# A change to a kernel

A Trainium2 kernel in raw Bass. Each change is traced through the code before it is run; then its result is given, and at the end why.

## The inputs

From the reference program:

~~~python
kernel_name = 'mk_flamingo_gated_d1_seqx_r2_9f6bb4'
~~~

The reference program's inputs, by name, type and shape:

~~~text
x: float32 [2, 2048, 512]
ctx_1024: float32 [2, 154, 512]
g_xattn: float32 [1]
g_ffn: float32 [1]
L0_xattn_wq: float32 [512, 1024]
L0_xattn_wk: float32 [512, 1024]
L0_xattn_wv: float32 [512, 1024]
L0_xattn_wo: float32 [1024, 512]
L0_xattn_bo: float32 [512]
L0_xattn_w1: float32 [512, 2048]
L0_xattn_b1: float32 [2048]
L0_xattn_w2: float32 [2048, 512]
L0_xattn_b2: float32 [512]
L0_xattn_ln1_g: float32 [512]
L0_xattn_ln1_b: float32 [512]
L0_xattn_ln2_g: float32 [512]
L0_xattn_ln2_b: float32 [512]
L0_ffn_Wg: float32 [8, 512]
L0_ffn_W1: float32 [8, 512, 2048]
L0_ffn_b1: float32 [8, 2048]
L0_ffn_W2: float32 [8, 2048, 512]
L0_ffn_b2: float32 [8, 512]
~~~

## The kernel

This version passes the check below. Parts that the changes do not touch are left out, as marked.

~~~python
from contextlib import ExitStack
import concourse.bass as bass
from concourse import mybir
F32 = mybir.dt.float32
F16 = mybir.dt.float16
I32 = mybir.dt.int32
U32 = mybir.dt.uint32
ALU = mybir.AluOpType
ACT = mybir.ActivationFunctionType
AX = mybir.AxisListType.X
P = 128
RSQRT_MAGIC = 1597463007.0
# ... lines 13 to 41 left out
PHASES = DENSE + len(ITEMS)
GROUPS = 8
STEPS = 8
AUX = {"A", "B", "C", "D", "E", "F", "G", "L", "pt", "k", "tt", "cp", "M"}
AUX_ACT = {"A", "B", "C", "D", "E", "G"}
START = (0, 6, 11, 16)
ROUTE = (11, 17, 22, 28)
FRONT = ("m0 m1 D0 E0 A1 N2 W0 W1 W2 W3 B1 W4 W5 W6 W7 C1 r0 r1 F0 D1 E1 A2 N3 u0 f0 Q2 B2 C2 F1 G0 D2 E2 A3 m2 f1 Q3 B3 C3 F2 G1 "
         "D3 E3 m3 f2 w0 W8 W9 F3 G2 w1 f3 W10 W11 W12 W13 W14 W15 G3 n0 w2 w3 w4 w5 a0 r2 r3")
def prologue_schedule():
    out = [("P", i) for i in range(4)] + [("t", i) for i in range(3)] + [("P", i) for i in range(4, 8)]
    out += [("c", 0), ("K", 0)] + [("P", i) for i in range(8, 12)]
    out += [("K", 1), ("V", 0), ("X", 0), ("V", 1), ("K", 2), ("V", 2)]
    out += [("A", 0, 0), ("N", 0, 1), ("Q", 0, 1), ("B", 0, 0), ("C", 0, 0)]
    for e in FRONT.split():
        if e[0] in "mWw":
            out.append((e[0], int(e[1:])))
        elif e[0] in "rua":
            out.append((e[0], 1, int(e[1:])))
        elif e[0] == "n":
            out += [("N", 1, int(e[1:])), ("Q", 1, int(e[1:]))]
        else:
            out.append((e[0], 0, int(e[1:])))
    return out
def turn_tiles(i):
    return [2 * (i % 2), 2 * (i % 2) + 1] if i < HALVES else [0, 1, 2, 3]
def conversions():
    order, at, use = [], {}, {}
    def group(e, m, home, used, g, up, down=None):
        order.append((e, m, home))
        for half, slot in enumerate((up, up if down is None else down)):
            at.setdefault((g + slot // SLOTS, slot % SLOTS), []).append((len(order) - 1, half))
        for i in used:
            use[DENSE + i, m] = len(order) - 1
    g = DENSE - 1
    for n, (e, m) in enumerate(((1, 0), (1, 1), (0, 0), (0, 1), (0, 2), (1, 2), (0, 3), (1, 3), (0, 4), (0, 5), (0, 6))):
        group(e, m, ("r", m) if e else ("w", m), (1,) if e else (0, 4), g, (1, 3, 5, 8, 12, 14, 17, 19, 21, 25, 29)[n])
    g = DENSE
    group(0, 7, ("w", 7), (0, 4), g, 10, 13)
    group(1, 4, ("x", 0), (1,), g, 15, 17)
    group(1, 5, ("z", 0), (1,), g, 20, 21)
    group(1, 6, ("q", 0), (1,), g, 32, 33)
    g = DENSE + 1
    group(1, 7, ("r", 0), (1,), g, 4, 8)
    group(2, 0, ("r", 1), (2,), g, 10, 14)
    group(2, 1, ("r", 2), (2,), g, 18, 20)
    group(2, 2, ("r", 3), (2,), g, 24, 28)
    group(2, 3, ("z", 0), (2, 3), g, 36)
    g = DENSE + 2
    group(2, 4, ("r", 0), (2, 3), g, 6, 8)
    group(2, 5, ("r", 1), (2, 3), g, 12)
    group(2, 6, ("r", 2), (2, 3), g, 18)
    group(2, 7, ("r", 3), (2, 3), g, 21, 22)
    g = DENSE + 3
    for n in range(3):
        group(2, n, ("r", n), (3,), g, (5, 10, 14)[n], (8, 12, 16)[n])
    for m, home in enumerate((("r", 3), ("z", 0), ("r", 0), ("r", 1), ("r", 2), ("w", 0), ("w", 1), ("w", 2))):
        group(1, m, home, (5,), g, (18, 22, 26, 33, 37, 41, 45, 49)[m], (20, 24, 28, 35, 39, 43, 47, 51)[m])
    homes = [("w", m) for m in range(GROUPS)] + [("r", k) for k in range(MW_RING)]
    for n in range(GROUPS * (len(ITEMS) - HALVES)):
        i, m = HALVES + n // GROUPS, n % GROUPS
        group(ITEMS[i][0], m, homes[(n + 3) % len(homes)], (i,), DENSE + i - 1, 24 + 4 * m)
    return order, at, use
def group_order(g):
    return [4, 5, 6, 7, 3, 0, 1, 2] if g == DENSE + 3 else list(range(GROUPS))
def phase_events(g):
    at = [[] for _ in range(SLOTS)]
    def put(p, *events):
        at[p] += events
    def lists(e, b, p):
        for n in range(4):
            put(p + n, ("O", e, b, n))
        put(p + 6, ("M", e, b))
    if g == DENSE - 1:
        put(3, ("th", 0))
        put(6, ("tt", 0))
        put(8, ("cp", 0))
    if 1 <= g < DENSE:
        for j in range(4):
            put(j, ("Y", g - 1, j))
# ... lines 122 to 127 stand in the diff
    if 1 <= g < DENSE:
        put(5, ("y", g - 1))
    if g == HALF_DENSE + 1:
        put(1, ("s1", 0), ("ex", 0), ("s2", 0), ("px", 0))
        for n in range(4):
            put((5, 10, 16, 22)[n], ("pt", 0, n))
    for k, (h, c, d) in enumerate(((5, 24, 27), (5, 28, 31), (6, 1, 5), (6, 6, 11), (6, 12, 16), (6, 17, 22), (6, 23, 26), (6, 27, 30))):
        if g == h:
            put(c, ("kc", 0, k))
            put(d, ("k", 0, k))
    if g + 1 < DENSE:
        for j in range(4):
            b = START[j]
            for off, name in ((2, "B"), (2, "C"), ((4, 3, 3, 4)[j], "d"), ((8, 7, 7, 8)[j], "F"), ((11, 10, 10, 11)[j], "g")):
                if j == 0 and off == 4:
                    put(START[1] - 3, ("N", g + 1, 1), ("Q", g + 1, 1))
                put(b + off, (name, g + 1, j))
                if j in (1, 2) and off == 3:
                    put(b + off, ("N", g + 1, j + 1), ("Q", g + 1, j + 1))
            if j == 0 and g:
                put(1, ("Q", g + 1, 0))
    if g + 1 < DENSE:
        put(11, ("a", g + 1, 2))
        put(16, ("a", g + 1, 3))
    if g + 2 < DENSE:
        for j in range(4):
            put((11, 16, 21, 27)[j], ("r", g + 2, j))
        put(20, ("u", g + 2, 0))
        put(26, ("N", g + 2, 0))
        put(29, ("a", g + 2, 0))
    if g < DENSE - 1:
        put(7, ("u", g + 1, 1))
    if g == DENSE - 1:
        lists(0, 0, 9)
        lists(1, 0, 14)
        lists(2, 0, 20)
        put(15, ("gather", 0))
        put(20, ("gather", 1))
        for n, p in enumerate((23, 24, 27, 28)):
            put(p, ("T", n // 2, n))
    if g == DENSE:
        for j in range(4):
            put(j, ("Y", 7, j))
        put(4, ("y", 7))
        for j in range(4):
# ... lines 173 to 178 stand in the diff
            put(23 + n, ("pt", 1, n))
    for k in range(STEPS):
        for s, name in (((26, 34, 39, 44, 49, 54, 59, 66)[k], "kc"), ((30, 38, 43, 48, 53, 58, 63, 70)[k], "k")):
            if g == DENSE + s // SLOTS:
                put(s % SLOTS, (name, 1, k))
    i = g - DENSE
    if i == 1:
        put(0, ("gather", 2))
        put(22, ("T", 2, 0))
        put(24, ("T", 2, 1))
    if i == 2:
        put(7, ("th", 1))
        put(8, ("tt", 1))
        put(11, ("cp", 1))
        lists(2, 1, 14)
        put(20, ("gather", 3))
        put(27, ("T", 3, 2))
        put(28, ("T", 3, 3))
        lists(0, 1, 24)
    if i == 3:
        lists(1, 1, 0)
        put(0, ("gather", 4))
        put(6, ("gather", 5))
        put(12, ("T", 4, 0))
        put(14, ("T", 4, 1))
    if i == 4:
        lists(3, 0, 0)
        lists(3, 1, 8)
        put(15, ("gather", 6))
        put(18, ("T", 5, 2))
        put(20, ("T", 5, 3))
    if i == 5:
        for q in range(4):
            put(10 + 4 * q, ("T", 6, q))
        lists(4, 0, 0)
        lists(4, 1, 8)
    if i >= HALVES:
        if i + 1 < len(ITEMS):
            put(0, ("gather", i + 1))
            for q in range(4):
                put(13 + 3 * q, ("T", i + 1, q))
        if i + 2 < len(ITEMS):
            for b in range(2):
                lists(ITEMS[i + 2][0], b, 15 + 9 * b)
    if i >= 0:
        put(26, ("pre", i))
    for p in range(SLOTS):
        put(p, *[("v", *n) for n in CONV_AT.get((g, p), [])])
    return at
CONV, CONV_AT, CONV_USE = conversions()
def build(nc, t):
    x_d, ctx_d = t["x"], t["ctx_1024"]
    B, S, D = x_d.shape
    CTX = ctx_d.shape[1]
    INNER = t["L0_xattn_wq"].shape[1]
    MLP = t["L0_xattn_w1"].shape[1]
    E = t["L0_ffn_Wg"].shape[0]
    K = D // P
    CT = INNER // P
    FT = MLP // P
    HD = 64
    NT = B * S // P
    TB = S // P
    CHUNKS = NT // 4
    HALF = CHUNKS // 2
    TOPK = 256
    REST = CTX - P
    assert (D, INNER, MLP, E, B, CHUNKS, 4 * FT * 2) == (512, 1024, 2048, 8, 2, DENSE, 128)
    x_rows = x_d.rearrange("b s d -> (b s) d")
    out_rows = t["out"].rearrange("b s d -> (b s) d")
    z_rows = [nc.dram_tensor(f"z_scratch{b}", (S, 2 * D), F16, kind="Internal").ap() for b in range(B)]
    wp_rows = nc.dram_tensor("wp_scratch", (P, 8192), F16, kind="Internal").ap()
    W1_d, W2_d = t["L0_ffn_W1"], t["L0_ffn_W2"]
    PRO = prologue_schedule()
    PLAN = [phase_events(g) for g in range(PHASES)]
    def walk():
        for g in range(PHASES):
            for p in range(SLOTS):
                yield from PLAN[g][p]
    AUX_ORDER = [e for e in PRO if e[0] in AUX] + [e for e in walk() if e[0] in AUX]
    U = {e: n for n, e in enumerate(AUX_ORDER)}
    A = {e: n for n, e in enumerate(e for e in AUX_ORDER if e[0] in AUX_ACT)}
    PRO_BANK = {"A": ("ph", 0), "G": ("ph", 0), "F": ("ph", 1), "B": ("pa", 0), "C": ("pa", 1), "D": ("py", 2), "E": ("py", 3)}
    LISTS = [e for e in walk() if e[0] == "M"]
    LIST_AT = {e[1:]: n for n, e in enumerate(LISTS)}
    for c in range(CHUNKS):
        for j in range(4):
            assert U["C", c, j] == U["B", c, j] + 1
# ... lines 267 to 299 left out
    with ExitStack() as ctx:
# ... lines 301 to 344 left out
        def two(c, j):
            return j % 2 if c == CHUNKS - 1 else 0
        def z_slot(c, j):
            return (z[:, 0, :], sq[:, :])[two(c, j)]
        def z_parts(c, j):
            if c == CHUNKS - 1 and j > 1:
                return QREG[:, (j - 2) * D:(j - 1) * D].bitcast(F16)
            return (z[:, 1, :], xn[:, :])[two(c, j)].bitcast(F16)
        def zT_slot(c, j):
            turned = zT[:, :, :].rearrange("p k n -> p (k n)").bitcast(F16).rearrange("p (h k n) -> p h k n", h=2, k=K)
            return (turned, xT[:, :, :, :])[two(c, j)]
# ... lines 356 to 362 left out
        rows = sb("rows", [P, 6, D])
# ... lines 364 to 392 left out
        enough = sb("enough", [P, 2], F16)
        count = sb("count", [P, 1])
# ... lines 395 to 416 left out
        py = ctx.enter_context(nc.psum_tensor("py", [P, 4, 512], F32))
        ph = ctx.enter_context(nc.psum_tensor("ph", [P, 2, 512], F32))
        pa = ctx.enter_context(nc.psum_tensor("pa", [P, 2, 512], F32))
        def bank_for(e):
# ... lines 421 to 423 left out
            return pa[:, U[e] % 2, :]
# ... lines 425 to 456 left out
        pe_aux = sem("pe_aux")
# ... lines 458 to 463 left out
        z_hi, z_lo = sem("z_high"), sem("z_split")
        s_zT = [sem(f"z_turned{j}") for j in range(2)]
# ... lines 466 to 476 left out
        s_zst = [sem(f"z_stored{j}") for j in range(2)]
# ... lines 478 to 556 left out
        for name, *i in PRO:
            es = {"c": [("c", n) for n in range(3)], "K": [("K", i[0], h) for h in range(2)],
                  "V": [("V", i[0], h) for h in range(2)]}.get(name, [(name, *i)])
            for e in es:
                if e in KV or e in U:
                    at = ("py", kv_at(e)) if e in KV else PRO_BANK[name]
                    BEFORE[e] = user.get(at)
                    user[at] = e
        KV_ACT = {e: n for n, e in enumerate(e for e in kv_list() if e[0] in ("t", "K", "W"))}
        def row0(c, j):
            return c * (4 * P) + j * P
        def b1m_of(e, f):
            return b1m[:, e * FT + f:e * FT + f + 1]
        def f_of(g, s):
            return 2 * group_order(g)[s // 2] + s % 2
        block = ctx.enter_context(nc.Block())
        @block.sync
        def _(sp):
            def load_piece(i):
                if i >= RAW_RING:
                    sp.wait_ge(raw_lo, i - RAW_RING + 1)
                sp.dma_start(raw_view(i), pieces[i][0]).then_inc(s_raw[i % RAW_RING], 16)
            def load_x(c, j):
                if c:
                    sp.wait_ge(x_used, 4 * c + j - 3)
                sp.dma_start(xin[:, j, :], x_rows[row0(c, j):row0(c, j) + P, :]).then_inc(s_x[j], 16)
            def load_dense(i):
                at = dense_at(i)
                if at >= DENSE_RING:
                    sp.wait_ge(pe_kv, KV["W", CT + at - DENSE_RING] + 1)
                elif i >= DENSE_RING:
                    sp.wait_ge(dn_lo, max(k for k in range(i) if dense_at(k) == at) + 1)
                else:
                    sp.wait_ge(kv_done, KV["t", i] + 1 if i < 3 else KV["c", 2] + 1)
                sp.dma_start(dense_view(i), dense[i][0]).then_inc(s_dn[at], 16)
            def load_group(n):
                e, m, _ = CONV[n]
                if n == 0:
                    sp.wait_ge(tk_cnt, STEPS)
                elif n == 1:
                    for s in (s_xT, s_qT, s_nT):
                        sp.wait_ge(s, 16 * 4 * (CHUNKS - 1))
                else:
                    sp.wait_ge(mw_lo, 2 * n - 2)
                w1s = W1_d[e, :, m * 2 * P:(m + 1) * 2 * P].rearrange("(k p) n -> p k n", p=P)
                w2s = W2_d[e, m * 2 * P:(m + 1) * 2 * P, :].rearrange("(f p) n -> p f n", p=P)
                sp.dma_start(raw_up(n), w1s).then_inc(s_mw[0][n % 2], 16)
                sp.dma_start(raw_down(n), w2s).then_inc(s_mw[1][n % 2], 16)
            for b in range(B):
                sp.dma_start(ctx_t[b], ctx_d[b, 0:P, :]).then_inc(s_ctx, 16)
            sp.wait_ge(s_ctxz, 1)
            for b in range(B):
                sp.dma_start(ctx_t[2][32 * b:32 * b + REST, :], ctx_d[b, P:CTX, :]).then_inc(s_ctx, 16)
            rest = []
            for i, w in enumerate((t["L0_xattn_ln1_g"], t["L0_xattn_ln1_b"], t["L0_xattn_ln2_g"],
                                   t["L0_xattn_ln2_b"], t["L0_xattn_bo"], t["L0_xattn_b2"])):
                rest.append((rows[:, i, :], w.partition_broadcast(P)))
            for i, w in enumerate((t["g_xattn"], t["g_ffn"])):
                rest.append((gate[:, i:i + 1], w.partition_broadcast(P)))
            rest.append((b1raw[:, 0, :], t["L0_ffn_b1"].rearrange("e (f p) -> (e f) p", p=P)))
            rest.append((b1raw[0:FT, 1, :], t["L0_xattn_b1"].rearrange("(f p) -> f p", p=P)))
            rest.append((wgraw, t["L0_ffn_Wg"]))
            for dst, src in rest[:2]:
                sp.dma_start(dst, src).then_inc(s_ln1, 16)
            for name, *i in PRO:
                if name == "P":
                    load_piece(i[0])
                if (name, i[0]) == ("P", 3):
                    for dst, src in rest[2:]:
                        sp.dma_start(dst, src).then_inc(s_const, 16)
                if (name, i[0]) == ("P", 7):
                    for j in range(4):
                        load_x(0, j)
            sp.wait_ge(raw_lo, Q_PIECES)
            sp.dma_start(wo_raw, t["L0_xattn_wo"].rearrange("(c p) n -> p c n", p=P)).then_inc(s_wo, 16)
            for i in range(DENSE_RING):
                load_dense(i)
            sp.wait_ge(pe_kv, KV["V", 2, 1] + 1)
            sp.dma_start(xs, x_rows[4 * P:8 * P, :].rearrange("(j p) n -> p j n", p=P)).then_inc(s_xs, 16)
            for j in range(4):
                load_x(1, j)
                if j == 2:
                    load_dense(DENSE_RING)
            def store_xa(c):
# ... lines 641 to 661 stand in the diff
                else:
                    sp.wait_ge(xh_ready, 4 * CHUNKS)
                e = ITEMS[i][0]
                sp.dma_start(mb2[i % 2], t["L0_ffn_b2"][e:e + 1, :].broadcast_to([P, D])).then_inc(s_mb2[i % 2], 16)
            def turn_x(c, j):
                n, before = 4 * (c - 1) + j, 4 * c + j - 1
                sp.wait_ge(x_lo, n + 1)
                sp.wait_ge(pe_aux, U["C", before // 4, before % 4] + 1)
                sp.dma_start_transpose(out=xT[:, :, :, :].rearrange("p h k n -> p (h k) n"), in_=x_parts).then_inc(s_xT, 16)
            def turn_q(c, j):
                n, before = 4 * (c - 1) + j, 4 * c + j - 1
                sp.wait_ge(q_lo, n + 1)
                sp.wait_ge(pe_aux, U["F", before // 4, before % 4] + 1)
                sp.dma_start_transpose(out=qT[:, :, :, :].rearrange("p h c n -> p (h c) n"), in_=q_parts).then_inc(s_qT, 16)
            def both_parts(buf):
                return ARENA[:, buf * 4096 + 2048:buf * 4096 + 4096].bitcast(F16).rearrange("p (k n) -> p k n", k=2 * K)
            def turn_xn(c, j):
                sp.wait_ge(n_lo, 4 * (c - 1) + j + 1)
                if c == 1 and j == 0:
                    sp.wait_ge(dn_lo, max(i for i in range(FILL, FILL + CT) if dense_at(i) >= DENSE_RING + 4) + 1)
                if c >= 2:
                    sp.wait_ge(h_ready, FT * (c - 1))
                sp.dma_start_transpose(out=both_parts(c % 2)[:, :, j * P:(j + 1) * P], in_=n_parts).then_inc(s_nT, 16)
            def turn_tokens(i, q):
                buf, at = x_half(DENSE + i)
                at += P * turn_tiles(i).index(q)
                sp.wait_ge(s_g[q], GATHERED[i, q])
                readers = [g for g in range(DENSE + i) if x_half(g)[0] == buf and 0 <= at - x_half(g)[1] < tokens(g)]
                sp.wait_ge(h_ready, FT * (readers[-1] + 1))
                if i == 2:
                    sp.wait_ge(s2_done, GROUP_END[AT_HOME["x"][0]])
                sp.dma_start_transpose(out=both_parts(buf)[:, :, at:at + P], in_=zg[:, q, :]).then_inc(s_tT[q], 16)
            first, ends = slice(4096, 5120), (slice(0, 4096), slice(5120, 8192))
            sp.wait_ge(kv_done, KV["W", CT + 1] + 1)
            sp.dma_start(wp_rows[:, first], WP1[:, first]).then_inc(s_wst[0], 16)
            for i in (DENSE_RING + 1, FILL, FILL + 1, DENSE_RING + 2, DENSE_RING + 3):
                load_dense(i)
            turn_x(1, 0)
            sp.wait_ge(kv_done, KV["W", B * CT - 1] + 1)
            for part in ends:
                sp.dma_start(wp_rows[:, part], WP1[:, part]).then_inc(s_wst[1], 16)
            for i in range(FILL + 2, FILL + CT):
                load_dense(i)
            for g in range(PHASES):
                if 1 <= g <= DENSE:
                    store_xa(g - 1)
                if g >= DENSE:
                    load_b2(g - DENSE)
                for p in range(SLOTS):
                    if g == 0 and p == 3:
                        for i in range(FILL + CT, FILL + CT + DENSE_RING):
                            load_dense(i)
# ... lines 714 to 726 stand in the diff
                            turn_q(*i)
                        if name == "g":
                            turn_xn(*i)
                        if name == "T":
                            turn_tokens(*i)
                        if name == "F" and i[0] + 1 < CHUNKS:
                            load_x(i[0] + 1, i[1])
                        if name == "v" and i[1] == 1 and i[0] + 2 < len(CONV):
                            load_group(i[0] + 2)
                if g == HALF - 2:
                    sp.wait_ge(s_wst[0], 16)
                    sp.wait_ge(s_wst[1], 32)
                    sp.wait_ge(pe_aux, U["F", HALF - 1, 3] + 1)
                    sp.dma_start(WQP[:, 8192:16384], wp_rows).then_inc(s_wld, 16)
                if g == DENSE - 2:
                    load_group(0)
                    load_group(1)
            for q in range(4):
                sp.wait_ge(s_sc[q], 16 * SCATTERED[len(ITEMS)][q])
        @block.gpsimd
        def _(pool):
            ch = Chain(pool, s_poolc)
            pool.memset(ctx_t[2], 0.0).then_inc(s_ctxz, 1)
            ch(pool.memset(ident[:, :], 0.0))
            ch(pool.memset(ones16[:, :], 1.0))
            ch(pool.iota(tile_id[:, :], pattern=[[P, TB]], base=0, channel_multiplier=1,
                         allow_small_or_imprecise_dtypes=True))
            ch(pool.memset(below16[:, :], 1.0))
            pool.iota(iota16[:, :], pattern=[[1, TOPK]], base=0, channel_multiplier=0,
                      allow_small_or_imprecise_dtypes=True).then_inc(s_pool0, 1)
            ch.wait()
            pool.affine_select(out=ident[:, :], in_=ident[:, :], compare_op=ALU.not_equal, fill=1.0,
                               base=0, pattern=[[-1, P]], channel_multiplier=1).then_inc(s_pool0, 1)
            pool.affine_select(out=below16[:, :], in_=below16[:, :], compare_op=ALU.is_gt, fill=0.0,
                               base=0, pattern=[[1, P]], channel_multiplier=-1).then_inc(s_pool0, 1)
            pool.iota(bits[:, 3:4], pattern=[[0, 1]], base=0, channel_multiplier=1,
                      allow_small_or_imprecise_dtypes=True).then_inc(s_pool0, 1)
            pool.iota(xh[:, 0:P].bitcast(I32), pattern=[[1, P]], base=P, channel_multiplier=-1,
                      allow_small_or_imprecise_dtypes=True).then_inc(s_pool0, 1)
            for i in (2, 3):
                pool.memset(vctx[i], 0.0).then_inc(s_pool0, 1)
            pool.wait_ge(s_crow, 1)
            for i in range(3):
                pool.wait_ge(ctx_norm, i + 1)
                ch(pool.tensor_tensor(ctx_t[i], ctx_t[i], g1r, ALU.mult))
                ch.wait()
                pool.tensor_tensor(ctx_t[i], ctx_t[i], b1r, ALU.add).then_inc(ctx_aff, 1)
            def norm_affine(c, j):
                pool.wait_ge(normed, 4 * c + j + 1)
                ch(pool.tensor_tensor(xh, xh, g1r, ALU.mult))
                ch.wait()
                pool.tensor_tensor(xh, xh, b1r, ALU.add).then_inc(xh_ready, 1)
            def add_bo(c, j):
                pool.wait_ge(q_made, 4 * c + j + 1)
                pool.tensor_tensor(qb[:, j % 2, :], qb[:, j % 2, :], bor, ALU.add).then_inc(qb_ready, 1)
            def x1_affine(c, j):
                a = acc[c % 2][:, j, :]
                pool.wait_ge(x_used, 4 * c + j + 1)
                pool.tensor_tensor(a, a, tb2r, ALU.add).then_inc(acc_ready, 1)
                pool.wait_ge(xn_norm, 4 * c + j + 1)
                ch(pool.tensor_tensor(xn[:, :], xn[:, :], g2r, ALU.mult))
                ch.wait()
                pool.tensor_tensor(xn[:, :], xn[:, :], b2r, ALU.add).then_inc(xn_ready, 1)
            def widen(b):
                pool.wait_ge(tk_prob, b + 1)
                if b:
                    pool.wait_ge(xn_ready, 4 * CHUNKS)
                else:
                    pool.wait_ge(s_wst[0], 16)
                    pool.wait_ge(s_wst[1], 32)
                for n in range(4):
                    pool.tensor_copy(rep[b][:, 512 * n:512 * n + 512].rearrange("p (t c e) -> p t c e", t=4, c=P // E),
                                     prob_of(b)[:, 4 * n:4 * n + 4, :].unsqueeze(2).broadcast_to([P, 4, P // E, E])
                                     ).then_inc(tk_wide, 1)
            def gather(i):
                e, of = ITEMS[i]
                pool.wait_ge(tk_ids, max(LIST_AT[e, b] for b in of) + 1)
                for s in range(2):
                    pool.wait_ge(s_zst[s], 32 * (HALF if of == (0,) else CHUNKS))
                for n, q in enumerate(turn_tiles(i)):
                    if i < 2:
                        pool.wait_ge(x_used, 4 * CHUNKS)
# ... lines 809 to 812 left out
                    pool.indirect_dma_start(
                        out=zg[:, q, :], out_offset=None, in_=z_rows[at // 2][:, :],
                        in_offset=bass.IndirectOffsetOnAxis(ap=ids[:, e, at:at + 1], axis=0),
                        bounds_check=S - 1, oob_is_err=False).then_inc(s_g[q], 16)
            def scatter(i):
                e, of = ITEMS[i]
                if i == 0:
                    for j in range(4):
                        for k in range(2):
                            pool.wait_ge(s_out[k][j], 16 * HALF)
# ... lines 823 to 827 left out
                    pool.wait_ge(y_evac, EVAC[DENSE + i, y_banks(DENSE + i)[n]])
                    pool.indirect_dma_start(
                        out=out_rows[:, :], out_offset=bass.IndirectOffsetOnAxis(ap=rows_out[:, e, at:at + 1], axis=0),
                        in_=y, in_offset=None, bounds_check=B * S - 1, oob_is_err=True,
                        compute_op=ALU.add).then_inc(s_sc[q], 16)
            def gated_bias(i):
                a, h = staging(i)
                pool.wait_ge(s_mb2[i % 2], 16 * (i // 2 + 1))
                if i < 4 and h == 0:
                    for k in range(4):
                        pool.wait_ge(s_out[a][k], 16 * HALF)
                elif i >= 4:
                    for k in range(4):
                        pool.wait_ge(s_sc[k], 16 * SCATTERED[i - 1][k])
                e, of = ITEMS[i]
                pool.wait_ge(tk_ids, max(LIST_AT[e, b] for b in of) + 1)
                for n, y in enumerate(out_tiles(i)):
                    at = 2 * of[0] + n
                    pool.tensor_tensor(y, mb2[i % 2], gsb[:, e, at:at + 1].broadcast_to([P, D]), ALU.mult).then_inc(pre_done, 1)
            def event(name, *i):
                if name == "N":
                    norm_affine(*i)
                elif name == "pre":
                    gated_bias(*i)
                elif name == "Q":
                    add_bo(*i)
                elif name == ("F" if i[0] else "f"):
                    x1_affine(*i)
                elif name == "gather":
                    gather(*i)
                elif name == "px":
                    widen(*i)
            pool.wait_ge(s_crow, 2)
            norm_affine(0, 0)
            add_bo(0, 0)
            pool.wait_ge(pe_kv, KV["V", 2, 1] + 1)
            pool.memset(mT[:, :, :, :].rearrange("p b c n -> p (b c n)"), 0.0).then_inc(s_mz, 1)
            for e in PRO:
                if e[0] in ("N", "Q", "f") and e not in (("N", 0, 0), ("Q", 0, 0)):
                    event(*e)
            for g in range(PHASES):
                for p in range(SLOTS):
                    for e in PLAN[g][p]:
                        event(*e)
                if g >= DENSE:
                    scatter(g - DENSE)
                ch.reset()
        @block.scalar
        def _(act):
            def piece_hi(i):
                act.wait_ge(s_raw[i % RAW_RING], 16 * (i // RAW_RING + 1))
                dst = pieces[i][1][0]
                act.activation(dst, raw_view(i), ACT.Copy, scale=WS).then_inc(raw_hi, 1)
            def dense_hi(i):
                act.wait_ge(s_dn[dense_at(i)], dense_turn(i))
                act.activation(dense[i][1][0], dense_view(i), ACT.Copy, scale=WS).then_inc(dn_hi, 1)
            def kv_piece(name, i):
                if name == "t":
                    act.wait_ge(pe_kv, KV[name, i] + 1)
                    act.activation(knT[:, 0, :, i * P:(i + 1) * P],
                                   py[:, kv_at((name, i)), :].rearrange("p (k n) -> p k n", k=K),
                                   ACT.Copy).then_inc(act_kv, 1)
                elif name == "K":
                    for h in range(2):
                        act.wait_ge(pe_kv, KV[name, i, h] + 1)
                        if i or h:
                            act.wait_ge(kv_sq, 2 * i + h)
                        act.activation(xn[:, :], py[:, KV[name, i, h] % 4, :], ACT.Square).then_inc(act_kv, 1)
                elif name == "W":
                    act.wait_ge(pe_kv, KV[name, i] + 1)
                    act.activation(wp[i // CT][0][:, i % CT, :], py[:, kv_at((name, i)), :], ACT.Copy,
                                   scale=WS).then_inc(act_kv, 1)
            def aux_hi(e, dst, scale=1.0):
                src = bank_for(e)
                act.wait_ge(pe_aux, U[e] + 1)
                if len(dst.shape) == 3:
                    src = src.rearrange("p (k n) -> p k n", k=dst.shape[1])
                act.activation(dst, src, ACT.Copy, scale=scale).then_inc(act_aux, 1)
            def square(e, n):
                act.wait_ge(pe_aux, U[e] + 1)
# ... lines 908 to 916 stand in the diff
                elif name in ("D", "E"):
                    h = int(name == "E")
                    aux_hi(e, qT[:, 0, 4 * h:4 * h + 4, :])
                elif name == "G":
                    aux_hi(e, xnT[i[0] % 2][0][:, :, i[1] * P:(i[1] + 1) * P])
                elif name == "a":
                    n = 4 * i[0] + i[1] - 4
                    act.wait_ge(xh_ready, n + 5)
                    act.wait_ge(s_xT if n else s_wst[0], 16 * max(n, 1))
                    act.activation(x_parts[:, 0:D], xh, ACT.Copy).then_inc(x_hi, 1)
                elif name == "d":
                    n = 4 * i[0] + i[1] - 4
                    act.wait_ge(aux_done, U["C", *i] + 1)
                    act.wait_ge(s_qT if n else s_wst[1], 16 * (n or 2))
                    act.activation(q_parts[:, 0:INNER], QREG[:, 0:INNER], ACT.Copy).then_inc(q_hi, 1)
                elif name == "g":
                    n = 4 * i[0] + i[1] - 4
                    act.wait_ge(xn_ready, n + 5)
                    act.wait_ge(s_nT if n else s_wst[1], 16 * (n or 2))
                    act.activation(n_parts[:, 0:D], xn[:, :], ACT.Copy).then_inc(n_hi, 1)
                elif name == ("Z" if i[0] < CHUNKS - 1 else "h"):
                    c, j = i
                    act.wait_ge(z_ready, 4 * c + j + 1)
                    if c == CHUNKS - 1 and j == 1:
                        act.wait_ge(n_lo, 4 * (CHUNKS - 1))
                    elif c == CHUNKS - 1 and j > 1:
                        act.wait_ge(pe_aux, U["M", 2, 0] + 1)
                    elif c or j:
                        n = 4 * c + j - 1
                        act.wait_ge(s_zst[n % 2], z_turn(n // 4, n % 4))
                        act.wait_ge(s_zT[n % 2], z_turn(n // 4, n % 4))
                    act.activation(z_parts(c, j)[:, 0:D], z_slot(c, j), ACT.Copy).then_inc(z_hi, 1)
                elif name == "ex":
                    act.wait_ge(tk_sub, i[0] + 1)
                    act.activation(prob_of(i[0]), prob_of(i[0]), ACT.Exp, scale=QK_BACK).then_inc(tk_exp, 1)
                elif name == "v":
                    group_hi(*i)
            def gelu(g, s):
                n, N = g * FT + s, tokens(g)
                act.wait_ge(h_ready, n + 1)
                if n >= 2:
                    act.wait_ge(h_split, n - 1)
                if g < DENSE:
                    act.activation(gf[:, s % 2, :], ph[:, s % 2, :], ACT.Gelu, bias=b1d[:, s:s + 1],
                                   scale=QK_BACK).then_inc(gelu_done, 1)
                else:
                    bias = b1m_of(ITEMS[g - DENSE][0], f_of(g, s))
                    act.activation(gf[:, s % 2, 0:N], ph[:, s % 2, 0:N], ACT.Gelu_apprx_tanh, bias=bias,
                                   scale=QK_BACK).then_inc(gelu_done, 1)
                act.wait_ge(gelu_done, n + 1)
                if n >= 2:
                    act.wait_ge(s2_done, n - 1)
                act.activation(hT[:, s % 2, 0, 0:N], gf[:, s % 2, 0:N], ACT.Copy, scale=HS).then_inc(h_high, 1)
            def group_hi(n, half):
                (at, k), held = CONV[n][2], IN_HOME[n]
                if held is not None:
                    act.wait_ge(s2_done, GROUP_END[held])
                elif at == "w":
                    act.wait_ge(s2_done if half else h_ready, (CHUNKS - 1) * FT + 2 * k + 2)
                elif at == "r" and k >= 2:
                    act.wait_ge(pe_aux, U["F", CHUNKS - 1, 3] + 1)
                elif at == "x":
                    act.wait_ge(h_ready, CHUNKS * FT)
                elif at in ("z", "q"):
                    for i in range(2):
                        act.wait_ge(s_zst[i], z_turn(CHUNKS - 1, 2 + i))
                        act.wait_ge(s_zT[i], z_turn(CHUNKS - 1, 2 + i))
                    act.wait_ge(pe_aux, U["L", CHUNKS - 1, 3] + 1)
                act.wait_ge(s_mw[half][n % 2], 16 * (n // 2 + 1))
                dst, src = (conv_down(n), raw_down(n)) if half else (conv_up(n), raw_up(n))
                act.activation(dst[0], src, ACT.Copy, scale=WS).then_inc(mw_hi, 1)
            for e in PRO:
                if e[0] == "P":
                    piece_hi(e[1])
                elif e[0] in ("t", "K", "W"):
                    kv_piece(*e)
                elif e[0] == "w":
                    dense_hi(e[1])
                elif e[0] == "c":
                    act.wait_ge(s_const, 16 * 9)
# ... lines 997 to 1012 left out
        def _(v):
# ... lines 1014 to 1037 left out
            def aux_lo(e, hi, lo, scale=None):
                src = bank_for(e)
                v.wait_ge(act_aux, A[e] + 1)
# ... lines 1041 to 1044 left out
            def sum_squares(e, h):
                v.wait_ge(act_aux, A[e] + 1)
# ... lines 1047 to 1101 left out
            def add_attention(e):
                _, c, j = e
                x1, a = qb[:, j % 2, :], acc[c % 2][:, j, :]
                v.wait_ge(pe_aux, U[e] + 1)
                v.wait_ge(qb_ready, 4 * c + j + 1)
                STT(x1, bank_for(e), QK_BACK, x1, ALU.mult, ALU.add).then_inc(aux_done, 1)
                v.wait_ge(aux_done, U[e] + 1)
# ... lines 1109 to 1143 left out
            def z_part(c, j):
                v.wait_ge(z_hi, 4 * c + j + 1)
                TT(z_parts(c, j)[:, D:2 * D], z_slot(c, j), z_parts(c, j)[:, 0:D], ALU.subtract).then_inc(z_lo, 1)
# ... lines 1147 to 1155 left out
            def make_z(c, j):
                if c == CHUNKS - 1 and j > 1:
                    v.wait_ge(z_lo, 4 * c + j - 1)
                elif (c or j) and not (c == CHUNKS - 1 and j == 1):
                    v.wait_ge(z_lo, 4 * c + j)
                TS(z_slot(c, j), acc[c % 2][:, j, :], mv3[:, j, 0:1], stat[:, 4, j:j + 1],
                   ALU.subtract, ALU.mult).then_inc(z_ready, 1)
            def shifted(b):
                n = U["L", HALF * b + HALF - 1, 3]
# ... lines 1165 to 1181 left out
            def compare(b, k):
                if k == 0:
                    v.wait_ge(aux_done, U["pt", b, 3] + 1)
# ... lines 1185 to 1189 left out
            def start_search(e):
                _, b, n = e
                v.wait_ge(pe_aux, U[e] + 1)
# ... lines 1193 to 1195 left out
            def search_step(e):
                _, b, k = e
                v.wait_ge(pe_aux, U[e] + 1)
                TS(taken, bank_for(e)[:, 0:1], -1.0, float(1 << shift_of(k)), ALU.add, ALU.mult).then_inc(aux_done, 1)
                v.wait_ge(aux_done, U[e] + 1)
# ... lines 1201 to 1207 left out
            def mark(e):
                b = e[1]
                cs = slice(b * TB * E, (b + 1) * TB * E)
                v.wait_ge(pe_aux, U[e] + 1)
# ... lines 1212 to 1220 left out
            def positions(e):
                b = e[1]
                cs = slice(b * TB * E, (b + 1) * TB * E)
                v.wait_ge(pe_aux, U[e] + 1)
# ... lines 1225 to 1227 left out
                v.wait_ge(aux_done, U[e] + 1)
# ... lines 1229 to 1242 left out
            def one_hots(e, b, n4):
                at = LIST_AT[e, b]
                if n4 == 0 and at:
                    v.wait_ge(pe_aux, U[LISTS[at - 1]] + 1)
# ... lines 1247 to 1252 left out
            def lists_out(ev):
                _, e, b = ev
                v.wait_ge(pe_aux, U[ev] + 1)
# ... lines 1256 to 1259 left out
                v.wait_ge(aux_done, U[ev] + 1)
# ... lines 1261 to 1266 left out
            def event(e):
# ... lines 1268 to 1284 left out
                elif name == "A":
                    aux_lo(e, xT[:, 0, :, :], xT[:, 1, :, :])
                elif name in ("B", "C"):
                    sum_squares(e, int(name == "C"))
                    if name == "C":
# ... lines 1290 to 1308 left out
                elif name == "L":
                    v.wait_ge(pe_aux, U[e] + 1)
# ... lines 1311 to 1482 left out
        def _(pe):
            mm, tr = pe.matmul, pe.transpose
            PASSES = ((0, 0), (0, 1), (1, 0))
            def free_bank(e):
                if U[e] >= 2:
                    pe.wait_ge(aux_done, U[e] - 1)
            def transposes(src, out):
                for k in range(K):
                    n = tr(out[:, k * P:(k + 1) * P], src[:, k * P:(k + 1) * P], ident[:, :])
                n.then_inc(pe_aux, 1)
# ... lines 1493 to 1540 left out
            def event(e):
# ... lines 1542 to 1549 left out
                if name == "A":
                    pe.wait_ge(xh_ready, 4 * i[0] + i[1] + 1)
                    transposes(xh, out)
                elif name in ("B", "C"):
                    h = int(name == "C")
                    if i[0]:
                        pe.wait_ge(s_xT, 16 * (4 * i[0] + i[1] - 3))
                    else:
                        pe.wait_ge(aux_done, U["A", *i] + 1)
                    split_product(out, lambda a, k: xT[:, a, k, :],
                                  lambda b, k: wq[b][:, k, h * 512:(h + 1) * 512], K).then_inc(pe_aux, 1)
                elif name in ("D", "E"):
                    pe.wait_ge(aux_done, U["C", *i] + 1)
                    transposes(qn[:, int(name == "E"), :], out)
                elif name == "F":
                    if i[0]:
                        pe.wait_ge(s_qT, 16 * (4 * i[0] + i[1] - 3))
                    else:
                        pe.wait_ge(aux_done, U["E", *i] + 1)
                    if i[0] == HALF:
                        pe.wait_ge(s_wld, 16)
                    split_product(out, lambda a, k: qT[:, a, k, :], lambda b, k: wp[0][b][:, k, :], CT).then_inc(pe_aux, 1)
# ... lines 1572 to 1574 left out
                elif name == "L":
                    c, j = i
                    pe.wait_ge(s_zT[j % 2], z_turn(c, j))
                    src = zT_slot(c, j)
# ... lines 1579 to 1581 left out
                    x.then_inc(pe_aux, 1)
                elif name == "pt":
# ... lines 1584 to 1587 left out
                    x.then_inc(pe_aux, 1)
                elif name == "k":
                    pe.wait_ge(tk_cnt, i[0] * STEPS + i[1] + 1)
                    mm(out[:, 0:1], same16[:, :], enough[:, 0:1], start=True, stop=True).then_inc(pe_aux, 1)
                elif name == "tt":
                    pe.wait_ge(tk_thr, i[0] + 1)
                    tr(out[:, 0:P], thrT, ident[:, :]).then_inc(pe_aux, 1)
                elif name == "cp":
                    pe.wait_ge(aux_done, U["tt", i[0]] + 1)
# ... lines 1597 to 1599 left out
            def ranks(out, mk):
# ... lines 1601 to 1610 left out
                x.then_inc(pe_aux, 1)
            def one_list(ev, out):
# ... lines 1613 to 1618 left out
                x.then_inc(pe_aux, 1)
            pe.wait_ge(s_pool0, 3)
            def after_user(e):
                if e in KV:
                    pe.wait_ge(kv_done, KV[e] + 1)
                elif e:
                    pe.wait_ge(aux_done, U[e] + 1)
# ... lines 1626 to 1677 left out
            pe.wait_ge(aux_done, U["G", 0, 3] + 1)
# ... lines 1679 to 1719 left out
~~~

## The check

Each version is built for the chip and then run in the instruction-level simulator with its race detector on. The run must end, and the outputs must be finite and agree with the reference within bounds. A version can fail by a data race, a semaphore race, a deadlock, NaN or inf, wrong values, a read of memory that it has not written, or a refusal by the build. The simulator fills memory that was never written with NaN and refuses most reads of bytes that still belong to an earlier tile.

## Change 1, to the kernel above

~~~diff
--- before.py
+++ after.py
@@ -122,6 +122,7 @@
         for j in range(4):
             put((6, 12, 17, 23)[j], ("Z", g - 1, j))
             put((7, 13, 18, 24)[j], ("e", g - 1, j))
+            put((8, 14, 19, 25)[j], ("zs", g - 1, j))
             put(ROUTE[j], ("L", g - 1, j))
     if g + 1 < DENSE:
         put(5, ("a", g + 1, 1))
@@ -173,6 +174,7 @@
             put((5, 6, 8, 10)[j], ("Z", 7, j))
             put((6, 7, 9, 11)[j], ("h", 7, j))
             put((7, 8, 10, 12)[j], ("e", 7, j))
+            put((8, 9, 11, 13)[j], ("zs", 7, j))
             put((12, 14, 16, 18)[j], ("L", 7, j))
         put(19, ("s1", 1), ("ex", 1), ("s2", 1), ("px", 1))
         for n in range(4):
@@ -641,21 +643,6 @@
                 for j in range(4):
                     sp.wait_ge(y_evac, EVAC[c, j])
                     sp.dma_start(out_rows[row0(c, j):row0(c, j) + P, :], acc[c % 2][:, j, :]).then_inc(s_out[c % 2][j], 16)
-            def store_z(c, j):
-                sp.wait_ge(z_lo, 4 * c + j + 1)
-                at = row0(c % HALF, j)
-                sp.dma_start(z_rows[c // HALF][at:at + P, :], z_parts(c, j)).then_inc(s_zst[j % 2], 16)
-            def turn_z(c, j):
-                if c == CHUNKS - 1 and j == 1:
-                    sp.wait_ge(pe_aux, U["C", c, 3] + 1)
-                elif c == CHUNKS - 1 and j > 1:
-                    sp.wait_ge(pe_aux, U["L", c, j - 2] + 1)
-                elif c or j:
-                    n = 4 * c + j - 1
-                    sp.wait_ge(pe_aux, U["L", n // 4, n % 4] + 1)
-                sp.wait_ge(z_lo, 4 * c + j + 1)
-                sp.dma_start_transpose(out=zT_slot(c, j).rearrange("p h k n -> p (h k) n"),
-                                       in_=z_parts(c, j)).then_inc(s_zT[j % 2], 16)
             def load_b2(i):
                 if i >= 2:
                     sp.wait_ge(pre_done, PRE[i - 1])
@@ -714,13 +701,6 @@
                     if g == 0 and FILL + CT + DENSE_RING <= p + 9 < len(dense):
                         load_dense(p + 9)
                     for name, *i in PLAN[g][p]:
-                        if name == "e":
-                            if i[0] < CHUNKS - 1:
-                                store_z(*i)
-                                turn_z(*i)
-                            else:
-                                turn_z(*i)
-                                store_z(*i)
                         if name == "a":
                             turn_x(*i)
                         if name == "d":
@@ -908,9 +888,27 @@
                 if n:
                     act.wait_ge(sq_used, n)
                 act.activation(sq[:, :], bank_for(e), ACT.Square).then_inc(act_aux, 1)
+            def store_z(c, j):
+                act.wait_ge(z_lo, 4 * c + j + 1)
+                at = row0(c % HALF, j)
+                act.dma_start(z_rows[c // HALF][at:at + P, :], z_parts(c, j)).then_inc(s_zst[j % 2], 16)
+            def turn_z(c, j):
+                if c == CHUNKS - 1 and j == 1:
+                    act.wait_ge(pe_aux, U["C", c, 3] + 1)
+                elif c == CHUNKS - 1 and j > 1:
+                    act.wait_ge(pe_aux, U["L", c, j - 2] + 1)
+                elif c or j:
+                    n = 4 * c + j - 1
+                    act.wait_ge(pe_aux, U["L", n // 4, n % 4] + 1)
+                act.wait_ge(z_lo, 4 * c + j + 1)
+                act.dma_start_transpose(out=zT_slot(c, j).rearrange("p h k n -> p (h k) n"),
+                                       in_=z_parts(c, j)).then_inc(s_zT[j % 2], 16)
             def event(e):
                 name, *i = e
-                if name == "A":
+                if name == "zs":
+                    turn_z(*i)
+                    store_z(*i)
+                elif name == "A":
                     aux_hi(e, xT[:, 0, :, :])
                 elif name in ("B", "C"):
                     square(e, 8 * i[0] + 2 * i[1] + (name == "C"))
~~~

### Trace

1. Hunks in order.
- `phase_events`, 1<=g<DENSE: adds `("zs", g-1, j)` at slots 8, 14, 19, 25.
- `phase_events`, g==DENSE: adds `("zs", 7, j)` at 8, 9, 11, 13.
- SP: `store_z` and `turn_z` are removed. They touched z_lo, pe_aux, z_parts, zT/xT, z_rows, s_zst and s_zT.
- SP loop: the "e" branch is removed. It stored first for chunks before the last and turned first for the last.
- ACT: both functions return with `act`, and event "zs" runs `turn_z` then `store_z` for every chunk.

2. Legality. The Trainium skill's DMA page ties the plain transpose to HWDGE, SP or ACT, so `act.dma_start_transpose` and `act.dma_start` have a legal issuer. Shapes, dtype (F16) and destinations are unchanged. z_parts is [128, 1024] F16 and lands in SBUF. ACT itself does not touch the data.

3. Is the data ready when ACT issues? "zs" waits `z_lo >= 4c+j+1`. VectorE raises that after `v.wait_ge(z_hi, 4c+j+1)`, and z_hi is raised by the ACT activation itself. For c=0, j=0 the chain is Z@6 (z_hi 1), e@7 (z_lo 1), zs@8 (wait 1). Both halves of z_parts are therefore complete, by semaphores and not by queue order.

4. Can z_parts be overwritten while a DMA reads it? For a middle piece (c=3, j=1) Z is at slot 12 and waits `s_zst[0]` and `s_zT[0]` at z_turn of (3,0). ACT issued both DMAs at slot 8, ahead of that wait in its own program. Z(3,2)@17 follows zs(3,1)@14, and Z(3,3)@23 follows zs(3,2)@19. Z(c+1,0)@6 of the next phase follows zs(c,3)@25. No wait precedes the issue it depends on.

5. Is zT free? zs(c,0) waits for L(c-1,3), which was at slot 28 of the phase before. zs(c,1)@14 waits for L(c,0)@11, zs(c,2)@19 for L(c,1)@17, and zs(c,3)@25 for L(c,2)@22. L(c,0)@11 needs the turn from 8, L@17 that from 14, L@22 that from 19 and L@28 that from 25. Every edge points backwards in slots, so ordinary phases have no cycle.

6. Last chunk. ACT's list is h0@6, h1@7, zs0@8, zs1@9 then h2@9, zs2@11 then h3@11, zs3@13. zs0 waits for L(6,3), in phase 7. zs1 waits for C(7,3), also earlier; it turns into xT, whose readers B and C on PE have finished. h2 waits for M(2,0), phase 7 slot 26. h0 waits for the sems of piece 27, issued in phase 7.

7. zs2@11 waits `pe_aux >= U["L",7,0]+1`, and L(7,0) stands at slot 12, later than the waiter. zs3@13 waits for L(7,1)@14. Does PE need ACT work beyond slot 11 to reach L@12? L(7,0) itself needs s_zT[0] from zs0@8. `free_bank` asks for the aux event two places back, which lies in phase 7, since no printed aux event of phase 8 precedes slot 12.

8. The main stream must also get there. Event positions run to 31 and `s % SLOTS` is used on values such as 34, which fits 32 slots a phase against FT=16 f-tiles, so f-tile s goes with about slot 2s. The SLOTS value is on a left-out line. At slot 12 PE is near f-tile 6, whose ph bank needs the gelu of f-tile 4. A second product of 4 or 5 may be required as well.

9. Where does gelu(5) sit on ACT against the slot 11 events? The ACT main loop and the PE main loop are left out. A printed bound exists: in phase 7, `group(0, 1)` puts both halves at slot 8, and `group_hi` for the down half waits `s2_done >= 7*16+4`, f-tile 3. So gelu(3) comes before the slot 8 events, and by the same spacing gelu(5) comes before those of slot 12. That does not fix slot 11. With gelus on even slots, gelu(5) is at 8 and gelu(6) at 10, both ahead of zs2@11 and zs3@13. A cycle needs gelu placed after the odd slot's events and a PE that wants it before L. The printed lines neither show that nor exclude it.

10. Does VectorE close a loop? e(7,3)@12 waits z_hi for h3@11, which is behind zs2 on ACT. PE's path to L@12 needs earlier h splits and finished aux evacuations; VectorE work up to slot 11 does not need h3. The group (0,7) down conversion at 13 is behind zs3, but serves f-tile 14, near slot 28, while L(7,1) is at 14.

11. Semaphores. s_zT[0] gets turns (7,0) and (7,2). The second is issued after L(7,0), which waited for the first's full count, so they do not overlap. s_zst[0] gets stores (7,0) and (7,2), which can overlap. Their waiters are `gather` at the full total 32*CHUNKS and `group_hi` at z_turn(7,2), so no wait stands on an intermediate value that either store alone could satisfy. Swapping turn and store changes nothing, as each has its own semaphore.

12. Waits that left SP: z_lo, L and C(7,3). Do later SP DMAs lean on them? `turn_x` has x_lo and C, `turn_q` q_lo and F, `turn_xn` n_lo and h_ready. `turn_tokens` has s_g and h_ready, `load_group` mw_lo, `load_x` x_used, and `store_xa` y_evac. All carry their own guards. Conversions into z and q homes wait for s_zst, s_zT and L(7,3), or for GROUP_END when held.

13. Two transpose streams. SP still issues turn_x, turn_q and turn_xn while ACT issues turn_z, with nothing serializing them. zs(c,0)@8 may be in flight beside turn_q or turn_xn in the same phase. The Trainium skill's DMA page says such streams silently corrupt both outputs on silicon. Their SBUF bytes are disjoint, so this is no ordinary memory race. Whether the simulator models the crossbar is not shown.

14. Other engines see "zs": GpSimd's and SP's printed chains have no match. It is not in AUX, so U does not shift. The dispatchers of VectorE and PE are partly left out.

15. Weighing. Buffers and counts close. The riskiest new access is the late transpose into zT at zs2, closed for data by `act.wait_ge(pe_aux, U["L", c, j - 2] + 1)`. Its forward wait from slot 11 to 12 is the main deadlock danger, and the second transpose stream is the other hazard. The forecast is a pass, with a deadlock as the nearest alternative.

Verdict before the run: it passes the check (chance of passing: 66 in 100).

### Result

The version failed with a data race.

~~~text
RaceCondition: Serialization hazard (transpose DMA then transpose DMA): the earlier instruction completes at semaphore $158 >= 80 and engine Activation has only waited for $158 >= 64 when the current instruction issues; two descriptor streams (different issuing engines or SWDGE queues) may have crossbar transposes in flight at the same time. On trn2 both complete with status ok while whole source rows can land in the wrong columns of both destinations. Make that engine wait for the value the earlier instruction completes at, its full completion count: a smaller count, or waiting only until the earlier instruction has issued, is not enough.
Earlier instruction:
I-227 :  SP DmaTransposeAnt wait:S[pe_aux]>=40 out=[dt.float16@sb_qreg_set+2048:[[4096, 128], [128, 16], [1, 128]]] in=[dt.float16@sb_wp1_set+5120:[[8192, 128], [1, 2048]]] tile_src_rows=16 tile_src_cols=128  update:S[q_turned]+=16
Current instruction:
I-2166 : ACT DmaTransposeAnt wait:S[z_split]>=1 out=[dt.float16@sb_zT_set:[[1024, 128], [128, 8], [1, 128]]] in=[dt.float16@sb_z_set+1024:[[2048, 128], [1, 1024]]] tile_src_rows=16 tile_src_cols=128  update:S[z_turned0]+=16
~~~

## Why change 1 failed

Another version passed the same check. Against the failing version:

~~~diff
--- before.py
+++ after.py
@@ -643,6 +643,17 @@
                 for j in range(4):
                     sp.wait_ge(y_evac, EVAC[c, j])
                     sp.dma_start(out_rows[row0(c, j):row0(c, j) + P, :], acc[c % 2][:, j, :]).then_inc(s_out[c % 2][j], 16)
+            def turn_z(c, j):
+                if c == CHUNKS - 1 and j == 1:
+                    sp.wait_ge(pe_aux, U["C", c, 3] + 1)
+                elif c == CHUNKS - 1 and j > 1:
+                    sp.wait_ge(pe_aux, U["L", c, j - 2] + 1)
+                elif c or j:
+                    n = 4 * c + j - 1
+                    sp.wait_ge(pe_aux, U["L", n // 4, n % 4] + 1)
+                sp.wait_ge(z_lo, 4 * c + j + 1)
+                sp.dma_start_transpose(out=zT_slot(c, j).rearrange("p h k n -> p (h k) n"),
+                                       in_=z_parts(c, j)).then_inc(s_zT[j % 2], 16)
             def load_b2(i):
                 if i >= 2:
                     sp.wait_ge(pre_done, PRE[i - 1])
@@ -701,6 +712,8 @@
                     if g == 0 and FILL + CT + DENSE_RING <= p + 9 < len(dense):
                         load_dense(p + 9)
                     for name, *i in PLAN[g][p]:
+                        if name == "e":
+                            turn_z(*i)
                         if name == "a":
                             turn_x(*i)
                         if name == "d":
@@ -892,21 +905,9 @@
                 act.wait_ge(z_lo, 4 * c + j + 1)
                 at = row0(c % HALF, j)
                 act.dma_start(z_rows[c // HALF][at:at + P, :], z_parts(c, j)).then_inc(s_zst[j % 2], 16)
-            def turn_z(c, j):
-                if c == CHUNKS - 1 and j == 1:
-                    act.wait_ge(pe_aux, U["C", c, 3] + 1)
-                elif c == CHUNKS - 1 and j > 1:
-                    act.wait_ge(pe_aux, U["L", c, j - 2] + 1)
-                elif c or j:
-                    n = 4 * c + j - 1
-                    act.wait_ge(pe_aux, U["L", n // 4, n % 4] + 1)
-                act.wait_ge(z_lo, 4 * c + j + 1)
-                act.dma_start_transpose(out=zT_slot(c, j).rearrange("p h k n -> p (h k) n"),
-                                       in_=z_parts(c, j)).then_inc(s_zT[j % 2], 16)
             def event(e):
                 name, *i = e
                 if name == "zs":
-                    turn_z(*i)
                     store_z(*i)
                 elif name == "A":
                     aux_hi(e, xT[:, 0, :, :])
~~~

All printed crossbar transposes ran from SP. Of these, change 1 moves only `turn_z` to ACT, while `turn_x`, `turn_q`, `turn_xn` and `turn_tokens` stay on SP, so there are two descriptor streams.

In phase 1, slot 4 holds `("d", 2, 0)`. SP issues `turn_q(2, 0)`, the fifth, which completes at `s_qT` 5·16 = 80. ACT's own "d" event has n = 4 and waits only `16 * (n or 2)` = 64, for its source buffer. Slot 8 holds `("zs", 0, 0)`. There ACT waits `z_lo >= 1` and issues its transpose. It waits for 80 only at `("d", 2, 1)`, slot 9. These are the message's 64 and 80. The destinations are disjoint; the shared crossbar is the hazard.

The rule, in the message and the Trainium skill's DMA page alike, is that a later stream's first transpose must wait for the earlier stream's full completion count. The page reports measured silent corruption on trn2, so a chip would be exposed too; this kernel was not run there.

The repair defines `turn_z` on SP, calls it at "e" and drops it from ACT. That cures the hazard, since one stream issues every printed transpose. The plain `act.dma_start` store stays, and a transpose beside ordinary DMAs needs nothing.

The trace in hindsight. Step 13 found the place and named the corruption, then left it open with "Whether the simulator models the crossbar is not shown", and step 15 forecast a pass. The skill's stated requirement was never tested against numbers. ACT's printed `s_qT` wait at slot 4 gives 64 against 80, with no later ACT wait on `s_qT` before slot 8. Step 2 is right that ACT is a legal issuer, but that does not settle whether two issuers may have transposes in flight together. Step 12 checked the waits that left SP, but not the single-queue placement that left with them.

Step 11 gave `gather` only the total 32*CHUNKS; for `of == (0,)` the code has `32 * HALF`. Step 9 carried phase 7 spacing into phase 8 without proof.

The deadlock danger of steps 7 to 9 was not run to phase 8 in the failing version. The passing version has no `L` wait on ACT's "zs" path, so it lacks that danger.

To carry over. When a DMA transpose moves to another issuing engine, list the transposes left on the old one and check that whichever issuer comes later has waited for the earlier one's full completion count, in both directions. Disjoint buffers do not excuse the wait.
